# A change to a kernel

A Trainium2 kernel in raw Bass. Each change is traced through the code before it is run; then its result is given, and at the end why.

## The inputs

From the reference program:

~~~python
kernel_name = 'mk_sandwich_d1_jaxref_r8_e04fa8'
_drawn_inputs = setup_inputs
def setup_inputs(seed: int=0):
    np.random.seed(seed)
    _w = jnp.asarray
    def _L0_attn_setup():
        import jax, jax.numpy as jnp
        import numpy as np
        DIM = 256
        HIDDEN = 256
        HEADS = 4
        HD = HIDDEN // HEADS
        EPS = 1e-06
        BATCH = 4
        SEQ = 256
        key = jax.random.key(seed)
        k0, k1, k2, k3 = jax.random.split(key, 4)
        s = 0.02
        x = jax.random.normal(k0, (BATCH, SEQ, DIM), dtype=jnp.float32)
        W_in = jax.random.normal(k1, (HIDDEN, DIM), dtype=jnp.float32) * s
        W_gate = jax.random.normal(k2, (4 * HIDDEN, HIDDEN), dtype=jnp.float32) * s
        b_gate = jnp.zeros((4 * HIDDEN,), dtype=jnp.float32)
        rms_w = jnp.ones((HD,), dtype=jnp.float32)
        W_out = jax.random.normal(k3, (DIM, HIDDEN), dtype=jnp.float32) * s
        return {'x': x, 'W_in': W_in, 'W_gate': W_gate, 'b_gate': b_gate, 'rms_w': rms_w, 'W_out': W_out}
    _L0_attn_in = _L0_attn_setup()
    def _L0_ffn_setup():
        import jax, jax.numpy as jnp
        import numpy as np
        ALPHA = 1.702
        LIMIT = 7.0
        TOP_K = 4
        B, S, H = (1, 128, 256)
        E, D = (16, 256)
        key = jax.random.key(seed)
        ks = jax.random.split(key, 7)
        s = 0.02
        return {'hidden_states': jax.random.normal(ks[0], (B, S, H), dtype=jnp.float32), 'router_weight': jax.random.normal(ks[1], (E, H), dtype=jnp.float32) * s, 'router_bias': jax.random.normal(ks[2], (E,), dtype=jnp.float32) * s, 'gate_up_proj': jax.random.normal(ks[3], (E, H, 2 * D), dtype=jnp.float32) * s, 'gate_up_proj_bias': jax.random.normal(ks[4], (E, 2 * D), dtype=jnp.float32) * s, 'down_proj': jax.random.normal(ks[5], (E, D, H), dtype=jnp.float32) * s, 'down_proj_bias': jax.random.normal(ks[6], (E, H), dtype=jnp.float32) * s}
    _L0_ffn_in = _L0_ffn_setup()
    _d = {'L0_attn_x': _L0_attn_in['x'], 'L0_attn_W_in': _L0_attn_in['W_in'], 'L0_attn_W_gate': _L0_attn_in['W_gate'], 'L0_attn_b_gate': _L0_attn_in['b_gate'], 'L0_attn_rms_w': _L0_attn_in['rms_w'], 'L0_attn_W_out': _L0_attn_in['W_out'], 'L0_ffn_router_weight': _L0_ffn_in['router_weight'], 'L0_ffn_router_bias': _L0_ffn_in['router_bias'], 'L0_ffn_gate_up_proj': _L0_ffn_in['gate_up_proj'], 'L0_ffn_gate_up_proj_bias': _L0_ffn_in['gate_up_proj_bias'], 'L0_ffn_down_proj': _L0_ffn_in['down_proj'], 'L0_ffn_down_proj_bias': _L0_ffn_in['down_proj_bias']}
    _x0 = _d['L0_attn_x']
    _d['L0_attn_x'] = jax.random.normal(jax.random.fold_in(jax.random.key(seed), 1), (16, 256, 256), dtype=_x0.dtype)
    del _x0
    return _d
def setup_inputs(seed=0):
    import zlib
    import numpy as np
    out = dict(_drawn_inputs(seed))
    spreads = {'L0_attn_b_gate': (0.0, 0.1), 'L0_attn_rms_w': (1.0, 0.2)}
    factors = {}
    for name, (base, spread) in spreads.items():
        noise = np.random.default_rng([zlib.crc32(name.encode()), seed]).standard_normal(out[name].shape)
        drawn = base * np.exp(spread * noise) if base else spread * noise
        out[name] = jnp.asarray(drawn.astype(out[name].dtype))
    for name, factor in factors.items():
        out[name] = (out[name] * factor).astype(out[name].dtype)
    return out
~~~

## The kernel

This version passes the check below. Parts that the changes do not touch are left out, as marked.

~~~python
import concourse.bass as bass
from concourse import mybir
from contextlib import ExitStack
import math
import numpy as np
P = 128
BATCH, SEQ, DIM = 16, 256, 256
TOKENS = BATCH * SEQ
HEADS, HD = 4, 64
PAIRS = 2
KT = DIM // P
BLK = 512
BT = BLK // P
NBLK = TOKENS // BLK
NTILE = TOKENS // P
GATES = 4 * DIM
CHUNKS = GATES // P
E, TOPK, FF = 16, 4, 256
ROW = DIM + 2 * E
REGION = TOKENS + P
PAD0 = E * REGION
ZROWS = TOKENS * TOPK
TILES = (ZROWS + E * (P - 1)) // P
UN = 8
YU = 12
ARENA = 15136
MU = 16
NB = 3
NX = 3
A_LAG, D_LAG = 3, 4
HELD = 12
EARLY = 48
PADS_AT = 16
EARLY_AT = 4
COUNT_AT = 1
LATE = TILES - EARLY
SPARE = TILES - ZROWS // P
LIMIT, ALPHA = 7.0, 1.702
GLU_TOP = LIMIT * (1.0 + math.tanh(LIMIT * ALPHA / 2))
EXP_LOW = 40
LN_EPS, RMS_EPS = 1e-5, 1e-6
MAGIC = float(0x5F1FFFF9)
ROOT_A, ROOT_B = 0.375 * 0.703952253, 0.375 * 0.703952253 * 2.38924456
SUMS = 2
PART = 1024
PARTS_GU, PARTS_DN = E * KT * 2 * FF // PART, E * KT * DIM // PART
PARTS = PARTS_GU + PARTS_DN
GU0 = PARTS_DN + 1
SLOTS = PARTS + 2
XRING = 5
CONV_DN = ((1, 4), (1, 6), (2, 2), (2, 4), (2, 6), (3, 2), (3, 4), (3, 6))
CONV_GU = ((4, 4), (4, 6), (5, 2), (5, 4), (5, 6), (6, 2), (6, 4), (6, 6), (7, 2), (7, 4), (7, 6),
           (8, 0), (8, 2), (8, 4), (8, 5), (8, 6))
SQUARE_AT = (((0, 4),) * 2 + ((0, 5),) * 2 + ((0, 6),) * 2 + ((0, 7),) * 2
             + ((1, 2), (1, 3), (1, 3), (1, 5), (1, 5), (1, 7), (1, 7))
             + ((2, 0),) + ((2, 4),) * 3 + ((2, 5),) + ((3, 0),) + ((3, 4),) * 3)
X_BITS, A_BITS = 11, 9
C_IDENT, C_HALF, C_IOTA, C_BASE, C_DEST, C_SEL = 0, 128, 130, 146, 162, 178
C_PAD = C_SEL + 8 * P
C_SPARE = C_PAD + 2 * E
C_LEN = C_SPARE + 2 * SPARE
DUMP0 = TOKENS
B_TRI, B_ONE = 0, 128
B_LEN = 256
# ... lines 65 to 83 left out
class Link:
    def __init__(self, eng, sem):
        self.eng, self.sem, self.n = eng, sem, 0
    def __call__(self, ins, apart=False):
        ins.then_inc(self.sem, 1)
        self.n += 1
        self.eng.wait_ge(self.sem, self.n)
        if apart:
            self.eng.nop(nofuse=True)
    def send(self, ins):
        ins.then_inc(self.sem, 1)
        self.n += 1
        return self.n
    def wait(self, count):
        self.eng.wait_ge(self.sem, count)
def build(nc, x, w_in, w_gate, b_gate, rms_w, w_out, w_router, b_router, w_gu, b_gu, w_dn, b_dn,
# ... lines 100 to 102 left out
    ALU = mybir.AluOpType
    ACT = mybir.ActivationFunctionType
    AX = mybir.AxisListType.X
    ds = bass.ds
    ctx = ExitStack()
    with ctx:
        def sb(name, shape, dt=f32):
            return ctx.enter_context(nc.sbuf_tensor(name, shape, dt))
        def sem(name):
            return ctx.enter_context(nc.semaphore(name))
        routed = nc.dram_tensor("routed", [PAD0 + SPARE * P, ROW], f32, kind="Internal").ap()
        neg_mem = nc.dram_tensor("neg_mem", [E, 2 * FF], f32, kind="Internal").ap()
        bias_mem = nc.dram_tensor("bias_mem", [E, 2 * FF], f32, kind="Internal").ap()
        routed16 = routed.bitcast(f16)
        pairs = routed.rearrange("r (c two) -> (r c) two", two=2)
        sums = [nc.dram_tensor(f"sums{a}", [TOKENS + (E + SPARE) * P, DIM], f32, kind="Internal").ap() for a in range(SUMS)]
        X = sb("X", [P, XRING * BT, DIM])
        W = sb("W", [P, SLOTS * PART])
        K = sb("K", [P, C_LEN])
        KB = sb("KB", [P, B_LEN], bf16)
# ... lines 123 to 132 left out
        PS = ctx.enter_context(nc.psum_tensor("PS", [P, 8, 512], f32))
# ... lines 134 to 139 left out
        def cut(n, parts=P):
            lo = at[0]
            at[0] += n
            assert at[0] <= ARENA
            return arena[0:parts, lo:lo + n]
# ... lines 145 to 155 left out
        x2T = yn_flat.rearrange("p (k t) -> p k t", k=KT)
        WoT = cut(PAIRS * DIM).rearrange("p (k g) -> p k g", k=PAIRS)
        WrT = cut(KT * E).rearrange("p (k g) -> p k g", k=KT)
# ... lines 159 to 183 left out
        def tiny(n, dt=f32, parts=P):
            lo = sat[0]
            sat[0] += n
            assert sat[0] <= 1024
            v = small[0:parts, lo:lo + n]
            return v if dt == f32 else v.bitcast(dt)
# ... lines 190 to 198 left out
        mr1 = tiny(NTILE)
        rs = tiny(BT + BT * HEADS + BT)
        r2, mr2, mr3 = tiny(BT), tiny(BT), tiny(BT)
        rT = tiny(P, parts=BT * HEADS)
        top = tiny(BT * 8).rearrange("p (j s) -> p j s", s=8)
        topi = tiny(BT * 8, u32).rearrange("p (j s) -> p j s", s=8)
        logit = PS[:, 7, 0:BT * E].rearrange("p (j s) -> p j s", s=E)
        wexp = tiny(BT * E).rearrange("p (j s) -> p j s", s=E)
        wsum = tiny(BT)
        dest = K[:, C_DEST:C_DEST + BT]
        st4 = tiny(2 * BT * 6).rearrange("p (j s) -> p j s", s=6)
        mv4 = tiny(2 * BT * 2).rearrange("p (j s) -> p j s", s=2)
        r4, mr4 = [[tiny(2 * BT) for _ in range(2)] for _ in range(2)]
# ... lines 212 to 228 left out
        before = sb("before", [P, E], bf16)
# ... lines 230 to 250 left out
        r1_ready, r3_ready = sem("r1_ready"), sem("r3_ready")
        x2_ready, x2T_mm, x2T_ready = sem("x2_ready"), sem("x2T_mm"), sem("x2T_ready")
        log_mm, wdiff, wexp_ready = sem("log_mm"), sem("wdiff"), sem("wexp_ready")
        chosen_ready, rank_mm, before_ready = sem("chosen_ready"), sem("rank_mm"), sem("before_ready")
        slot_ready = sem("slot_ready")
        rows_sent = [sem(f"rows_sent{b}") for b in range(2)]
        rows_free = sem("rows_free")
        v_link = sem("v_link")
        cnt_mm, cols_ready = sem("cnt_mm"), sem("cols_ready")
        tab_mm, tab_ready, pad_sent = sem("tab_mm"), sem("tab_ready"), sem("pad_sent")
        x_in = [sem(f"x_in{u}") for u in range(UN)]
        x_mm, xq_ready, ident16_ready = sem("x_mm"), sem("xq_ready"), sem("ident16_ready")
        meta_in = [sem(f"meta_in{u}") for u in range(MU)]
# ... lines 264 to 275 left out
        out_v = out.rearrange("(n p) d -> p n d", p=P)
        def steps(step):
            for s in range(NBLK + 2):
                step(s)
        def block_x(b):
            return X[:, BT * (b % XRING):BT * (b % XRING + 1), :]
        def order(n):
            return PARTS_GU + n if n < PARTS_DN else n - PARTS_DN
        def place(c):
            return c - PARTS_GU if c >= PARTS_GU else GU0 + c
        def held(table, top, eng, first, n):
            _, values = nc.values_load_multi_w_load_instructions(
                table[0:1, ds(first, n)], engines=[eng], min_val=0, max_val=top,
                skip_runtime_bounds_check_because="the table holds counts, capped at the last spare tile")
            return values
        def part(j):
            return (0, j, EARLY - j) if j < EARLY else (1, j - EARLY, TILES - j)
        def acc_bank(j):
            return j % 2 if j < EARLY else (j - EARLY + 2) % 3
        def tiles(step, eng=None, name=None):
            known = []
            for j in range(TILES + D_LAG):
# ... lines 298 to 306 left out
        def source(c):
            return W[:, (place(c) + 1) * PART:(place(c) + 2) * PART]
        def halves(c):
            both = W16[:, place(c) * 2 * PART:(place(c) + 1) * 2 * PART].rearrange(
                "p (e h x) -> p h e x", e=2 if c >= PARTS_GU else 1, h=2)
            return both[:, 0, :, :], both[:, 1, :, :]
        def on(s0, lag):
            return 0 <= s0 - lag < NBLK
        @block.sync
        def _(sp):
            sp.sem_inc(rows_free, 2)
            sp.sem_inc(squared, 1)
            sp.sem_inc(y2_ready, 2)
            def load_x(b):
                sp.dma_start(block_x(b), x_v[:, BT * b:BT * (b + 1), :]).then_inc(blk_in[b], 16)
            sp.dma_start(WiT, w_in).then_inc(s_gate, 16)
            sp.dma_start(WgT, w_gate).then_inc(s_gate, 16)
# ... lines 324 to 327 left out
            sp.dma_start(WoT, w_out).then_inc(s_w, 16)
            sp.dma_start(WrT[:, 0, :], w_router[:, 0, :]).then_inc(s_w, 16)
            sp.dma_start(WrT[0:P - 1, 1, :], w_router[0:P - 1, 1, :]).then_inc(s_w, 16)
            sp.dma_start(WrT[P - 1:P, 1, :], b_router[P - 1:P, :]).then_inc(s_w, 16)
            sp.dma_start(bG, b_gate).then_inc(s_w, 16)
            sp.dma_start(rmsw, rms_w).then_inc(s_w, 16)
            sp.dma_start(brow, b_gu).then_inc(s_w, 16)
            sp.dma_start(nrow, last_rows.rearrange("o e x -> (o e) x")).then_inc(nrow_in, 16)
            sp.dma_start(r_sub, w_router[P - 1:P, KT - 1, :].to_broadcast([P, E])).then_inc(s_w, 16)
            for b in range(2, XRING):
                load_x(b)
# ... lines 339 to 348 left out
            def store_x1(t):
                sp.wait_ge(r3_ready, t + 1)
                sp.dma_start(out_v[:, BT * t:BT * (t + 1), :], block_x(t)).then_inc(x1_sent, 16)
            def ring_x(b):
                store_x1(b - XRING)
                sp.wait_ge(x1_sent, 16 * (b - XRING + 1))
                sp.wait_ge(x2_ready, b - XRING + 1)
                load_x(b)
# ... lines 357 to 373 left out
            def pad(e):
                if e == 0:
                    sp.wait_ge(tab_ready, 2)
                first = held(tab_pad, E * REGION - P, mybir.EngineType.SP, e, 1)
                sp.dma_start(routed[ds(first[0], P), :], K[:, C_PAD - DIM:C_SPARE]).then_inc(pad_sent, 16)
# ... lines 379 to 408 left out
        def _(pe):
# ... lines 410 to 417 left out
            def keep_busy(count, bank):
                for _ in range(count):
                    mm(PS[:, bank, 0:B_LEN], triB, KB[:, :], start=True, stop=True)
            def transposes_x(t):
                pe.wait_ge(xn_ready, t + 1)
                for k in range(KT):
                    for j in range(BT):
                        last = nc.tensor.transpose(PS[:, k, j * P:(j + 1) * P], xn[:, j, k * P:(k + 1) * P], ident)
                    last.then_inc(xT_mm, 1)
# ... lines 427 to 443 left out
            def rms_transpose(t):
                pe.wait_ge(rms_ready, t + 1)
                nc.tensor.transpose(PS[0:BT * HEADS, 6, P:2 * P], rs[:, BT:BT + BT * HEADS], ident).then_inc(rT_mm, 1)
            def rms_spread(t):
                if t:
                    pe.wait_ge(yn_ready, t)
                keep_busy(6, 4)
                pe.wait_ge(rT_ready, t + 1)
                for q in range(PAIRS):
                    for j in range(BT):
                        lo = C_SEL + (j * PAIRS + q) * P
                        last = mm(PS[:, 4 + q, j * P:(j + 1) * P], K[0:BT * HEADS, lo:lo + P], rT,
                                  start=True, stop=True)
                last.then_inc(rb_mm, 1)
            def out_product(t):
                pe.wait_ge(h_ready, t + 1)
                for j in range(BT):
                    for q in range(PAIRS):
                        last = mm(PS[:, 4 + j // 2, (j % 2) * DIM:(j % 2 + 1) * DIM], hT[:, q, j * P:(j + 1) * P],
                                  WoT[:, q, :], start=(q == 0), stop=(q == PAIRS - 1))
                last.then_inc(y_mm, 1)
            def transposes_x2(t):
                pe.wait_ge(x2_ready, t + 1)
                for k in range(KT):
                    for j in range(BT):
                        last = nc.tensor.transpose(PS[:, k, j * P:(j + 1) * P], x2[:, j, k * P:(k + 1) * P], ident)
                    last.then_inc(x2T_mm, 1)
            def logits(t):
                if t:
                    pe.wait_ge(slot_ready, t)
                else:
                    pe.wait_ge(wr_ready, 2)
                    pe.wait_ge(scale_ready, 1)
                pe.wait_ge(x2T_ready, 2 * t + 2)
                for j in range(BT):
                    for k in range(KT):
                        last = mm(PS[:, 7, E * j:E * (j + 1)], x2T[:, k, j * P:(j + 1) * P], WrT[:, k, :],
                                  start=(k == 0), stop=(k == KT - 1))
                last.then_inc(log_mm, 1)
            def ranks(t):
                pe.wait_ge(chosen_ready, t + 1)
                pe.wait_ge(before_ready, t + 1)
                R = PS[:, 7, 256:256 + BT * E].rearrange("p (j e) -> p j e", e=E)
                if t == EARLY_AT:
                    mm(PS[:, 7, 448:448 + E], oneB, before[:, :], start=True, stop=False)
                    mm(PS[:, 7, 448:448 + E], oneB, chosen[:, 0, :], start=False, stop=False)
                    for j in range(1, BT):
                        mm(PS[:, 7, 448:448 + E], oneB, chosen[:, j, :], start=False, stop=(j == BT - 1))
                mm(R, triB, chosen[:, :, :], start=True, stop=False)
                mm(R, oneB, before[:, :].unsqueeze(1).to_broadcast([P, BT, E]), start=False, stop=False)
                for j in range(BT - 1):
                    last = mm(R[:, j + 1:BT, :], oneB,
                              chosen[:, j:j + 1, :].to_broadcast([P, BT - 1 - j, E]),
                              start=False, stop=(j == BT - 2))
                last.then_inc(rank_mm, 1)
            def peaks(n):
                pe.wait_ge(peak_ready, n + 1)
                nc.tensor.transpose(PS[:, 7, 320:320 + P], spread, ident).then_inc(peak_mm, 1)
# ... lines 502 to 508 left out
            def step(s):
                new, mid, old = on(s, 0), on(s, 1), on(s, 2)
                for c in range(CHUNKS):
                    if (s, c) == (NBLK, 2):
                        table_rows(0)
                    if c == CHUNKS - 1 and on(s, -1):
                        transposes_x(s + 1)
                    if s and new and c == 0:
                        keep_busy(6, 6)
                    if new:
                        gates(s, c)
                    if c == 1 and mid:
                        mean_square(s - 1)
                    if (s, c) in ((1, 2), (4, 0)):
                        peaks(s // 4)
                    if c == 3 and mid:
                        rms_transpose(s - 1)
                    if c == 3 and mid:
                        rms_spread(s - 1)
                    if c == 3 and old:
                        transposes_x2(s - 2)
                    if c == 4 and old:
                        logits(s - 2)
                    if c == 4 and mid:
                        out_product(s - 1)
                    if c == 6 and old:
                        ranks(s - 2)
            pe.wait_ge(s_const, 32)
            pe.wait_ge(s_w, 16 * 8)
            pe.wait_ge(wc_copy, 4)
            transposes_x(0)
            pe.wait_ge(kb_ready, 1)
            steps(step)
            pe.wait_ge(low_done, PARTS)
            def row_transposes(j):
                pe.wait_ge(x_in[j % UN], 16 * (j // UN + 1))
# ... lines 545 to 619 left out
        def _(act):
            def copy(o, i, **kw):
                return nc.scalar.activation(o, i, ACT.Copy, **kw)
# ... lines 623 to 626 left out
            def evac_x(t):
                for k in range(KT):
                    act.wait_ge(xT_mm, 2 * t + (k + 1))
                    copy(xT[:, k, :], PS[:, k, :]).then_inc(xT_ready, 1)
            def gate_chunk(t, c):
# ... lines 632 to 639 left out
                nc.scalar.activation((g_c, g_i, g_f, g_o[t % 2])[kind][:, q, :], PS[:, 2 + c % 2, :],
                                     ACT.Exp if kind == 1 else ACT.Tanh, bias=bG[:, c:c + 1],
                                     scale=1.0 if kind < 2 else 0.5).then_inc(gate_act, 1)
                if c == 5:
                    act.wait_ge(gate_act, 8 * t + 6)
                    copy(g_f, g_f, bias=0.5, scale=0.5).then_inc(f_ready, 1)
            def norm_x(t):
                for j in range(BT):
                    n = slice(BT * t + j, BT * t + j + 1)
                    last = nc.scalar.activation(xn[:, j, :], block_x(t)[:, j, :], ACT.Identity,
                                                bias=mr1[:, n], scale=r1[:, n])
                last.then_inc(xn_ready, 1)
            def norm_x1(t):
                act.wait_ge(r3_ready, t + 1)
                if t:
                    act.wait_ge(lo_ready, t)
                for j in range(BT):
                    last = nc.scalar.activation(x2[:, j, 0:DIM - 1], block_x(t)[:, j, 0:DIM - 1],
                                                ACT.Identity, bias=mr3[:, j:j + 1], scale=rs[:, j:j + 1])
                last.then_inc(x2_ready, 1)
            def row_high(t):
                if t < 2:
                    act.wait_ge((bias_out, nrow_out)[t], 16)
                act.wait_ge(x2_ready, t + 1)
                act.wait_ge(rows_free, t + 1)
                copy(rows16[t % 2][:, :, 0:DIM], x2, scale=float(2 ** X_BITS)).then_inc(hi_ready, 1)
            def square(t):
                act.wait_ge(cell_ready, t + 1)
                if t:
                    act.wait_ge(y_mm, t)
                nc.scalar.activation(csq, cell, ACT.Square).then_inc(csq_ready, 1)
            def rms_row(t):
                act.wait_ge(rT_mm, t + 1)
                copy(rT, PS[0:BT * HEADS, 6, P:2 * P]).then_inc(rT_ready, 1)
            def tanh_c(t):
                act.wait_ge(cn_ready, t + 1)
                nc.scalar.activation(cn, cn, ACT.Tanh, scale=rmsw).then_inc(tanh_ready, 1)
            def norm_y(t):
                act.wait_ge(r2_ready, t + 1)
                if t:
                    act.wait_ge(log_mm, t)
                for j in range(BT):
                    last = nc.scalar.activation(yn[:, j, :], PS[:, 4 + j // 2, (j % 2) * DIM:(j % 2 + 1) * DIM],
                                                ACT.Identity, bias=mr2[:, j:j + 1], scale=r2[:, j:j + 1])
                last.then_inc(yn_ready, 1)
            def evac_x2(t):
                for k in range(KT):
                    act.wait_ge(x2T_mm, 2 * t + (k + 1))
                    copy(x2T[:, k, :], PS[:, k, :]).then_inc(x2T_ready, 1)
            def weights_exp(t):
                act.wait_ge(wdiff, t + 1)
                nc.scalar.activation(wexp, wexp, ACT.Exp).then_inc(wexp_ready, 1)
            def squares(n):
                c = order(n)
# ... lines 694 to 699 left out
            def high(n):
# ... lines 701 to 709 left out
                nc.scalar.activation(hi, source(c).rearrange("p (e x) -> p e x", e=2 if c >= PARTS_GU else 1), ACT.Copy,
                                     scale=w_scale[c >= PARTS_GU]).then_inc(high_done, 1)
            def weight_work(s, c):
                for n, at in enumerate(SQUARE_AT):
                    if at == (s, c):
                        squares(n)
                for n, at in enumerate(CONV_DN + CONV_GU):
                    if at == (s, c):
                        high(n)
            def step(s):
                new, mid, old = on(s, 0), on(s, 1), on(s, 2)
                for c in range(CHUNKS):
                    if c == 4 and old:
                        evac_x2(s - 2)
                    if c == 4 and mid:
                        tanh_c(s - 1)
                    if c == 0 and mid:
                        square(s - 1)
                    if c == CHUNKS - 1 and on(s, -1):
                        act.wait_ge(gate_mm, 8 * s + 8)
                        evac_x(s + 1)
                    if new:
                        gate_chunk(s, c)
                    if c == CHUNKS - 1 and mid:
                        norm_y(s - 1)
                    if c == CHUNKS - 1 and old:
                        row_high(s - 2)
                    if c == 1 and on(s, -1):
                        act.wait_ge(r1_ready, (1, 2, 3, 3, 3, 4, 5, 6)[s + 1])
                        norm_x(s + 1)
                    if c == 3 and mid:
                        rms_row(s - 1)
                    if c == 3 and old:
                        norm_x1(s - 2)
                    if c == 5 and old:
                        weights_exp(s - 2)
                    weight_work(s, c)
            act.wait_ge(r1_ready, 1)
            norm_x(0)
            evac_x(0)
            act.wait_ge(half_b, 1)
            steps(step)
            def evac_row(j):
                act.wait_ge(x_mm, j + 1)
                if j >= NX:
                    act.wait_ge(gu_mm, j + 1 - NX)
                copy(xq[j % NX].rearrange("p k t -> p (k t)"), xT16).then_inc(xq_ready, 1)
            def tile_step(j):
# ... lines 758 to 777 left out
            def evac_weights(g):
                act.wait_ge(sT_mm, g + 1)
                copy(sT[g], PS[0:E, 6 + g % 2, :]).then_inc(sT_ready, 1)
# ... lines 781 to 794 left out
        def _(pool):
            def wait(s, n):
                pool.wait_ge(s, n)
                if not isinstance(n, int):
                    pool.nop(nofuse=True)
            def scatter(t):
                b = t % 2
                per = BT * TOPK // 2
                pool.wait_ge(slot_ready, t + 1)
                pool.wait_ge(lo_ready, t + 1)
                for jk in range(BT * TOPK):
                    lane = jk % 2
                    idx = slot[b][:, jk:jk + 1].bitcast(u32)
                    pool.indirect_dma_start(routed, bass.IndirectOffsetOnAxis(ap=idx, axis=0),
                                            rows[b][:, jk // TOPK, :], None).then_inc(rows_sent[lane], 16)
                if t + 2 < NBLK:
                    for lane in range(2):
                        pool.wait_ge(rows_sent[lane], 16 * per * (t + 1))
                    pool.sem_inc(rows_free, 1)
            pool.wait_ge(nrow_out, 16)
            for e in range(E):
                if e % 2 == 0:
                    pool.wait_ge(s_moe[e // 2], 16)
                    pool.wait_ge(squared, 2 + PARTS_DN + e + 1)
                pool.dma_start(W[:, (GU0 + 1 + e) * PART:(GU0 + 2 + e) * PART].rearrange("p (k x) -> p k x", k=KT),
                               neg_mem[e:e + 1, :].unsqueeze(1).to_broadcast([P, KT, 2 * FF]),
                               accum_op=ALU.add).then_inc(minus_done, 16)
            for t in range(NBLK - 1):
                scatter(t)
            def last_row(jk):
                t = NBLK - 1
                if jk == 0:
                    pool.wait_ge(slot_ready, t + 1)
                    pool.wait_ge(lo_ready, t + 1)
                idx = slot[t % 2][:, jk:jk + 1].bitcast(u32)
                pool.indirect_dma_start(routed, bass.IndirectOffsetOnAxis(ap=idx, axis=0),
                                        rows[t % 2][:, jk // TOPK, :], None).then_inc(rows_sent[jk % 2], 16)
            for j in range(TILES):
                u = j % YU
                pool.wait_ge(meta_in[j % MU], 16 * (j // MU + 1))
                if j == 0:
                    pool.wait_ge(zero_sent, 16 * SUMS)
                pool.wait_ge(y2_ready, j + 3)
                if j >= SUMS:
                    pool.wait_ge(y_sent[(j - SUMS) % YU], 16 * ((j - SUMS) // YU + 1))
                pool.indirect_dma_start(sums[j % SUMS], bass.IndirectOffsetOnAxis(ap=dst[j % MU], axis=0),
                                        yb[u], None, compute_op=ALU.add).then_inc(y_sent[u], 16)
                if j % 2 and j // 2 < BT * TOPK:
                    last_row(j // 2)
            pool.wait_ge(x1_sent, 16 * NBLK)
            for g in range(NBLK):
                pool.wait_ge(yz_ready, g + 1)
                pool.dma_start(out_v[:, BT * g:BT * (g + 1), :], z[g], accum_op=ALU.add).then_inc(out_sent, 16)
        @block.vector
        def _(dve):
            v = nc.vector
            L = Link(dve, v_link)
# ... lines 852 to 871 left out
            def norms_x(lo, hi):
                L(v.tensor_scalar(nv[:, 0:hi - lo], mv1[:, lo:hi, 1], LN_EPS, None, ALU.add))
                newton(hi - lo, r1[:, lo:hi])
                v.scalar_tensor_tensor(mr1[:, lo:hi], mv1[:, lo:hi, 0], -1.0, r1[:, lo:hi], ALU.mult,
                                       ALU.mult).then_inc(r1_ready, 1)
# ... lines 877 to 896 left out
            def scan(t):
                dve.wait_ge(gate_act, 8 * t + 4)
                L(v.tensor_tensor(g_i, g_i, g_c, ALU.mult))
                dve.sem_inc(u_ready, 1)
                dve.wait_ge(f_ready, t + 1)
                for q in range(PAIRS):
                    for b in range(BLK // SEQ):
                        w = slice(b * SEQ, (b + 1) * SEQ)
                        last = v.tensor_tensor_scan(cell[:, q, w], g_f[:, q, w], g_i[:, q, w], 0.0,
                                                    ALU.mult, ALU.add)
                last.then_inc(cell_ready, 1)
# ... lines 908 to 916 left out
            def residual(t):
                dve.wait_ge(yn_ready, t + 1)
                L(v.tensor_tensor(block_x(t), block_x(t), yn, ALU.add))
                stats(lambda j: block_x(t)[:, j, :], mv3, LN_EPS)
            def block_norms(t, mid, old, ahead):
                if not old:
                    L(v.memset(nv[:, 0:BT], 1.0))
                if ahead:
                    L(v.tensor_scalar(nv[:, BT + BT * HEADS:2 * BT + BT * HEADS], mv1[:, BT * ahead:BT * (ahead + 1), 1],
                                      LN_EPS, None, ALU.add))
                if mid:
                    dve.wait_ge(ms_mm, t + 1)
                    L(v.tensor_scalar(nv[:, BT:BT + BT * HEADS], PS[:, 6, 0:BT * HEADS], 1.0 / HD, RMS_EPS,
                                      ALU.mult, ALU.add))
                    def done(ins):
                        ins.then_inc(rms_ready, 1)
                        dve.wait_ge(rms_ready, t + 1)
                    w = BT + BT * HEADS + (BT if ahead else 0)
                    newton(w, rs[:, 0:w], done)
                else:
                    newton(BT, rs[:, 0:BT])
                if old:
                    v.scalar_tensor_tensor(mr3, mv3[:, :, 0], -1.0, rs[:, 0:BT], ALU.mult, ALU.mult).then_inc(r3_ready, 1)
                if ahead:
                    n = slice(BT * ahead, BT * (ahead + 1))
                    L(v.tensor_copy(r1[:, n], rs[:, BT + BT * HEADS:2 * BT + BT * HEADS]))
                    v.scalar_tensor_tensor(mr1[:, n], mv1[:, n, 0], -1.0, r1[:, n], ALU.mult, ALU.mult).then_inc(r1_ready, 1)
            def y_stats(t):
                dve.wait_ge(y_mm, t + 1)
                stats(lambda j: PS[:, 4 + j // 2, (j % 2) * DIM:(j % 2 + 1) * DIM], mv2, 4 * LN_EPS)
            def y_norm(done=r2_ready):
                a, b, y, x = na[:, 0:BT], nb_[:, 0:BT], ny[:, 0:BT], nv[:, 0:BT]
                L(v.tensor_scalar(y.bitcast(i32), x.bitcast(i32), -0.5, MAGIC, ALU.mult, ALU.add))
                L(v.tensor_tensor(a, y, y, ALU.mult))
                L(v.scalar_tensor_tensor(b, a, -ROOT_A, x, ALU.mult, ALU.mult))
                L(v.scalar_tensor_tensor(y, b, ROOT_B, y, ALU.add, ALU.mult))
                L(v.tensor_tensor(a, y, y, ALU.mult))
                L(v.scalar_tensor_tensor(b, a, 64.0 / 9, x, ALU.mult, ALU.mult))
                L(v.scalar_tensor_tensor(a, b, -10.0 / 3, b, ALU.add, ALU.mult))
                L(v.scalar_tensor_tensor(r2, a, 5.0, y, ALU.add, ALU.mult))
                v.scalar_tensor_tensor(mr2, mv2[:, :, 0], -1.0, r2, ALU.mult, ALU.mult).then_inc(done, 1)
            def scale_cell(t):
                dve.wait_ge(rb_mm, t + 1)
                v.tensor_tensor(cn, cell, PS[:, 4:6, :], ALU.mult).then_inc(cn_ready, 1)
            def hidden(t):
                dve.wait_ge(tanh_ready, t + 1)
                v.scalar_tensor_tensor(hT, g_o[t % 2], 1.0, cn, ALU.add, ALU.mult).then_inc(h_ready, 1)
            JK = [P, BT, TOPK, E]
            def choose(t):
                dve.wait_ge(log_mm, t + 1)
                for j in range(BT):
                    last = v.max(top[:, j, :], logit[:, j, :])
                L(last, True)
                for j in range(BT):
                    last = v.max_index(topi[:, j, :], top[:, j, :], logit[:, j, :])
                L(last)
                v.tensor_tensor(wexp, logit, top[:, :, 0:1].to_broadcast([P, BT, E]), ALU.subtract).then_inc(wdiff, 1)
                L(v.tensor_tensor(oh[:, :, :, :], K[:, C_IOTA:C_IOTA + E].unsqueeze(1).unsqueeze(1).to_broadcast(JK),
                                  topi[:, :, 0:TOPK].unsqueeze(3).to_broadcast(JK), ALU.is_equal))
                with nc.allow_low_precision("counts up to four are exact in bfloat16"):
                    v.tensor_reduce(chosen[:, :, :], oh[:, :, :, :].rearrange("p j k e -> p j e k"), AX,
                                    ALU.add).then_inc(chosen_ready, 1)
            def row_low(t):
                dve.wait_ge(hi_ready, t + 1)
                v.scalar_tensor_tensor(rows16[t % 2][:, :, DIM:2 * DIM], x2, float(2 ** X_BITS),
                                       rows16[t % 2][:, :, 0:DIM], ALU.mult, ALU.subtract).then_inc(lo_ready, 1)
            def row_tails(t):
                Wb = Wd[:, ds(BT * t, BT), :]
                tails = rows[t % 2][:, :, DIM:ROW].rearrange("p j (e two) -> p j e two", two=2)
                v.tensor_scalar(tails[:, :, :, 0].bitcast(i32), dest.unsqueeze(2).to_broadcast([P, BT, E]),
                                float(BLK * t), None, ALU.add)
                dve.wait_ge(wexp_ready, t + 1)
                dve.wait_ge(chosen_ready, t + 1)
                L(v.tensor_tensor(wexp, wexp, chosen[:, :, :], ALU.mult))
                L(v.tensor_reduce(wsum, wexp, AX, ALU.add))
                L(v.reciprocal(wsum, wsum))
                L(v.tensor_tensor(Wb, wexp, wsum.unsqueeze(2).to_broadcast([P, BT, E]), ALU.mult))
                L(v.tensor_scalar(tails[:, :, :, 1], Wb, 0.5, None, ALU.mult))
            def slots(t):
                dve.wait_ge(rank_mm, t + 1)
                L(v.tensor_tensor(slot_e[:, :, :], PS[:, 7, 256:256 + BT * E].rearrange("p (j e) -> p j e", e=E),
                                  K[:, C_BASE:C_BASE + E].unsqueeze(1).to_broadcast([P, BT, E]), ALU.add))
                if t == EARLY_AT:
                    L(v.tensor_copy(cnt_i, PS[:, 7, 448:448 + E]))
                L(v.tensor_tensor(prod[:, :, :, :], oh[:, :, :, :],
                                  slot_e[:, :, :].unsqueeze(2).to_broadcast(JK), ALU.mult))
                with nc.allow_low_precision("one term of a sum is not zero, and it is an integer"):
                    v.tensor_reduce(slot[t % 2].rearrange("p (j k) -> p j k", k=TOPK), prod[:, :, :, :], AX,
                                    ALU.add).then_inc(slot_ready, 1)
                L(v.tensor_reduce(mstep[:, :], chosen[:, :, :].rearrange("p j e -> p e j"), AX, ALU.add))
                v.tensor_tensor(before[:, :], before[:, :], mstep[:, :], ALU.add).then_inc(before_ready, 1)
            def peak_row(which):
                lo, hi = ((0, PARTS_GU), (PARTS_GU, PARTS))[which]
                dve.wait_ge(squared, 1 + (PARTS_DN if which else PARTS))
                L(v.tensor_reduce(peak, ssq[:, lo:hi], AX, ALU.max))
                v.tensor_copy(spread, peak.to_broadcast([P, P])).then_inc(peak_ready, 1)
            def scales(which):
                dve.wait_ge(peak_mm, 2 - which)
                L(v.tensor_reduce(peak_all, PS[:, 7, 320:320 + P], AX, ALU.max))
                room = 1 if which else 4
                L(v.tensor_scalar(expo, peak_all.bitcast(i32), 23, None, ALU.logical_shift_right))
                L(v.tensor_scalar(expo, expo, room, None, ALU.add))
                L(v.tensor_scalar(expo, expo, 1, None, ALU.logical_shift_right))
                L(v.tensor_scalar(expo, expo, EXP_LOW, None, ALU.max))
                def power(o, sign, exponent):
                    return v.tensor_scalar(o.bitcast(i32), expo, sign * 2.0 ** 23, exponent * 2.0 ** 23, ALU.mult, ALU.add)
                if which == 0:
                    power(w_scale[0], -1, 205)
                    power(gu_inv, 1, 49 - X_BITS)
                    power(act_scale, 1, 49 - X_BITS + A_BITS)
                    L(power(gu_one, -1, 205 + X_BITS))
                    v.tensor_scalar(gu_lo, gu_one, 1.0 - LIMIT, None, ALU.mult)
                    v.tensor_scalar(glu_hi, gu_one, GLU_TOP, None, ALU.mult)
                    v.tensor_scalar(tanh_scale, gu_inv, ALPHA / 2, None, ALU.mult)
                    v.tensor_tensor(act_scale, act_scale, gu_inv, ALU.mult)
                    L(v.tensor_scalar(gu_hi, gu_one, 1.0 + LIMIT, None, ALU.mult))
                else:
                    power(w_scale[1], -1, 205)
                    L(power(y_inv, 1, 49 - A_BITS))
                dve.sem_inc(scale_ready, 1)
            lows = [0]
            def low():
                n = lows[0]
                lows[0] += 1
                dve.wait_ge(high_done, n + 1)
                hi, lo = halves(order(n))
                e = 2 if order(n) >= PARTS_GU else 1
                v.scalar_tensor_tensor(lo, source(order(n)).rearrange("p (e x) -> p e x", e=e), w_scale[e - 1],
                                       hi, ALU.mult, ALU.subtract).then_inc(low_done, 1)
            def table_cols(h):
                full = mstep[:, :]
                L(v.tensor_scalar(cnt_i, cnt_i, 7, None, ALU.logical_shift_right))
                L(v.tensor_copy(full, cnt_i))
                if h:
                    L(v.tensor_tensor(full, full, taken[:, 0:E], ALU.subtract))
                L(v.tensor_tensor_scan(ends, zero[:, 0:E], full, 0.0, ALU.add, ALU.add))
                if h:
                    L(v.scalar_tensor_tensor(rise, full, -float(P), rise, ALU.mult, ALU.add))
                else:
                    L(v.tensor_scalar(rise, full, -float(P), float(REGION), ALU.mult, ALU.add))
                L(v.tensor_scalar(passed, ends, nth, None, ALU.is_le))
                L(v.tensor_reduce(cols[:, 1:2], passed, AX, ALU.add))
                L(v.tensor_tensor(passed, passed, rise, ALU.mult))
                L(v.tensor_reduce(row_sum, passed, AX, ALU.add))
                if h:
                    L(v.tensor_scalar(cols[:, 1:2], cols[:, 1:2], float(E - 1), None, ALU.min))
                    L(v.tensor_scalar(cols[:, 0:1], row_sum, from_row, float(PAD0 + (SPARE - 1) * P), ALU.add, ALU.min))
                else:
                    L(v.scalar_tensor_tensor(cols[:, 0:1], nth, float(P), row_sum, ALU.mult, ALU.add))
                dve.sem_inc(cols_ready, 1)
            def left_over():
                L(v.memset(taken, 0.0))
                L(v.tensor_scalar(ends, ends, float(EARLY), None, ALU.min))
                L(v.tensor_copy(taken[:, 0:1], ends[:, 0:1]))
                L(v.tensor_tensor(taken[:, 1:E], ends[:, 1:E], ends[:, 0:E - 1], ALU.subtract))
                L(v.tensor_tensor(rise, taken[:, 1:E + 1], taken[:, 0:E], ALU.subtract))
                L(v.tensor_scalar(rise, rise, float(P), float(REGION), ALU.mult, ALU.add))
                L(v.tensor_tensor(from_row, taken[:, 0:1], nth, ALU.add))
                L(v.tensor_scalar(from_row, from_row, float(P), None, ALU.mult))
            def table_ints(h):
                n = LATE if h else EARLY
                row_at, e_at = [PS[0:1, 2, P + i * P:P + i * P + n] for i in range(2)]
                dve.wait_ge(tab_mm, h + 1)
                v.tensor_copy(tab_e[h][:, :], e_at)
                L(v.tensor_scalar(e_base[:, 0:n], e_at, float(DIM // 2), None, ALU.add))
                v.tensor_copy(tab_row[h][:, :], row_at)
                v.scalar_tensor_tensor(tab_m[h][:, :], row_at, float(ROW // 2), e_base[:, 0:n], ALU.mult,
                                       ALU.add).then_inc(tab_ready, 1)
            def step(s):
                mid, old = on(s, 1), on(s, 2)
                if mid:
                    scan(s - 1)
                if s == 1:
                    peak_row(1)
                if s == 4:
                    scales(0)
                if old:
                    residual(s - 2)
                if on(s, 3):
                    row_low(s - 3)
                if s in (2, 3, 4, 5, 6, 7, 8):
                    low()
                ahead = s + 2 if XRING <= s + 2 < NBLK else 0
                if ahead:
                    dve.wait_ge(blk_in[ahead], 16)
                    stats_x(ahead)
                if mid or old:
                    block_norms(s - 1, mid, old, ahead)
                if s == 1:
                    scales(1)
                if on(s, 3):
                    row_tails(s - 3)
                if s in (2, 3, 5, 6, 7, 8):
                    low()
                if s == 8:
                    low()
                if s == NBLK + 1:
                    slots(s - 3)
                if mid:
                    scale_cell(s - 1)
                    if on(s, 3):
                        slots(s - 3)
                    hidden(s - 1)
                if s == 8:
                    low()
                if s == NBLK:
                    table_ints(0)
                if old:
                    choose(s - 2)
                if s in (1, 2, 3, 4, 5, 6, 7, 8):
                    low()
                if mid:
                    y_stats(s - 1)
                    y_norm()
                if s == 3:
                    peak_row(0)
                if s == 8:
                    low()
                if s == EARLY_AT + 3:
                    table_cols(0)
                    left_over()
                if s == NBLK + 1:
                    row_low(s - 2)
                    row_tails(s - 2)
                    slots(s - 2)
                    assert lows[0] == PARTS
            steps(step)
            def a_low(j):
                dve.wait_ge(ah_ready, j + 1)
                v.scalar_tensor_tensor(al[j % 2], PS[:, 4 + j % 2, 0:FF].rearrange("p (k t) -> p k t", k=KT),
                                       act_scale, ah[j % 2], ALU.mult, ALU.subtract).then_inc(al_ready, 1)
            def tile_step(j):
                if 0 <= j - A_LAG < TILES:
# ... lines 1150 to 1191 left out
def kernel(**inputs):
# ... lines 1193 to 1195 left out
    def tiles_of(w):
        return np.ascontiguousarray(w.reshape(-1, P, w.shape[-1]).transpose(1, 0, 2))
# ... lines 1198 to 1203 left out
    arrays = {
# ... lines 1205 to 1208 left out
        "rms_w": np.ascontiguousarray(np.tile(a["L0_attn_rms_w"], 2).reshape(P, 1)),
# ... lines 1210 to 1221 left out
    args = [nc.dram_tensor(n, v.shape, f32, kind="ExternalInput").ap() for n, v in arrays.items()]
    out = nc.dram_tensor("out", [TOKENS, DIM], f32, kind="ExternalOutput").ap()
# ... lines 1224 to 1227 left out
~~~

## The check

Each version is built for the chip and then run in the instruction-level simulator with its race detector on. The run must end, and the outputs must be finite and agree with the reference within bounds. A version can fail by a data race, a semaphore race, a deadlock, NaN or inf, wrong values, a read of memory that it has not written, or a refusal by the build. The simulator fills memory that was never written with NaN and refuses most reads of bytes that still belong to an earlier tile. The race detector takes semaphore waits and drains, with what follows from them, as order. Queue order serves between TensorE's matmuls and transposes, except in the row-tile case below; on another engine it does not order a compute instruction's write after an earlier compute instruction's read, whatever the distance. It also counts as data races, when nothing orders them, two engines on one PSUM bank and 32-partition quadrant, reads included; two matmuls from different row tiles of one tiling mode into one bank and quadrant; and two Pool instructions in which different Q7 cores both read or both write the same 16 partitions, the cores being counted from each operand's start partition. A wait on an engine's compute instruction covers its earlier compute instructions. Most reads of SBUF or PSUM bytes last written under another tensor's name are refused, padding included.

## Change 1, to the kernel above

~~~diff
--- before.py
+++ after.py
@@ -30,9 +30,9 @@
 A_LAG, D_LAG = 3, 4
 HELD = 12
 EARLY = 48
-PADS_AT = 16
+PADS_AT = 24
 EARLY_AT = 4
-COUNT_AT = 1
+COUNT_AT = 8
 LATE = TILES - EARLY
 SPARE = TILES - ZROWS // P
 LIMIT, ALPHA = 7.0, 1.702
@@ -50,7 +50,7 @@
 XRING = 5
 CONV_DN = ((1, 4), (1, 6), (2, 2), (2, 4), (2, 6), (3, 2), (3, 4), (3, 6))
 CONV_GU = ((4, 4), (4, 6), (5, 2), (5, 4), (5, 6), (6, 2), (6, 4), (6, 6), (7, 2), (7, 4), (7, 6),
-           (8, 0), (8, 2), (8, 4), (8, 5), (8, 6))
+           (8, 0), (8, 1), (8, 2), (8, 3), (9, 0))
 SQUARE_AT = (((0, 4),) * 2 + ((0, 5),) * 2 + ((0, 6),) * 2 + ((0, 7),) * 2
              + ((1, 2), (1, 3), (1, 3), (1, 5), (1, 5), (1, 7), (1, 7))
              + ((2, 0),) + ((2, 4),) * 3 + ((2, 5),) + ((3, 0),) + ((3, 4),) * 3)
@@ -202,7 +202,7 @@
         rT = tiny(P, parts=BT * HEADS)
         top = tiny(BT * 8).rearrange("p (j s) -> p j s", s=8)
         topi = tiny(BT * 8, u32).rearrange("p (j s) -> p j s", s=8)
-        logit = PS[:, 7, 0:BT * E].rearrange("p (j s) -> p j s", s=E)
+        logit = [PS[:, 7 if t < NBLK - 1 else 3, 0:BT * E].rearrange("p (j s) -> p j s", s=E) for t in range(NBLK)]
         wexp = tiny(BT * E).rearrange("p (j s) -> p j s", s=E)
         wsum = tiny(BT)
         dest = K[:, C_DEST:C_DEST + BT]
@@ -254,7 +254,6 @@
         chosen_ready, rank_mm, before_ready = sem("chosen_ready"), sem("rank_mm"), sem("before_ready")
         slot_ready = sem("slot_ready")
         rows_sent = [sem(f"rows_sent{b}") for b in range(2)]
-        rows_free = sem("rows_free")
         v_link = sem("v_link")
         cnt_mm, cols_ready = sem("cnt_mm"), sem("cols_ready")
         tab_mm, tab_ready, pad_sent = sem("tab_mm"), sem("tab_ready"), sem("pad_sent")
@@ -314,7 +313,6 @@
             return 0 <= s0 - lag < NBLK
         @block.sync
         def _(sp):
-            sp.sem_inc(rows_free, 2)
             sp.sem_inc(squared, 1)
             sp.sem_inc(y2_ready, 2)
             def load_x(b):
@@ -469,15 +467,15 @@
                         last = nc.tensor.transpose(PS[:, k, j * P:(j + 1) * P], x2[:, j, k * P:(k + 1) * P], ident)
                     last.then_inc(x2T_mm, 1)
             def logits(t):
-                if t:
+                if 0 < t < NBLK - 1:
                     pe.wait_ge(slot_ready, t)
-                else:
+                if t == 0:
                     pe.wait_ge(wr_ready, 2)
                     pe.wait_ge(scale_ready, 1)
                 pe.wait_ge(x2T_ready, 2 * t + 2)
                 for j in range(BT):
                     for k in range(KT):
-                        last = mm(PS[:, 7, E * j:E * (j + 1)], x2T[:, k, j * P:(j + 1) * P], WrT[:, k, :],
+                        last = mm(logit[t][:, j, :], x2T[:, k, j * P:(j + 1) * P], WrT[:, k, :],
                                   start=(k == 0), stop=(k == KT - 1))
                 last.then_inc(log_mm, 1)
             def ranks(t):
@@ -527,12 +525,20 @@
                         rms_spread(s - 1)
                     if c == 3 and old:
                         transposes_x2(s - 2)
-                    if c == 4 and old:
-                        logits(s - 2)
-                    if c == 4 and mid:
-                        out_product(s - 1)
-                    if c == 6 and old:
-                        ranks(s - 2)
+                    if s < NBLK:
+                        if c == 4 and old:
+                            logits(s - 2)
+                        if c == 4 and mid:
+                            out_product(s - 1)
+                        if c == 6 and old:
+                            ranks(s - 2)
+                if s == NBLK:
+                    out_product(NBLK - 1)
+                    logits(NBLK - 2)
+                if s == NBLK + 1:
+                    ranks(NBLK - 2)
+                    logits(NBLK - 1)
+                    ranks(NBLK - 1)
             pe.wait_ge(s_const, 32)
             pe.wait_ge(s_w, 16 * 8)
             pe.wait_ge(wc_copy, 4)
@@ -661,7 +667,9 @@
                 if t < 2:
                     act.wait_ge((bias_out, nrow_out)[t], 16)
                 act.wait_ge(x2_ready, t + 1)
-                act.wait_ge(rows_free, t + 1)
+                if t >= 2:
+                    for lane in range(2):
+                        act.wait_ge(rows_sent[lane], 16 * (BT * TOPK // 2) * (t - 1))
                 copy(rows16[t % 2][:, :, 0:DIM], x2, scale=float(2 ** X_BITS)).then_inc(hi_ready, 1)
             def square(t):
                 act.wait_ge(cell_ready, t + 1)
@@ -744,11 +752,34 @@
                     if c == 5 and old:
                         weights_exp(s - 2)
                     weight_work(s, c)
+            def next_to_last():
+                s = NBLK
+                square(s - 1)
+                rms_row(s - 1)
+                norm_x1(s - 2)
+                weight_work(s, 0)
+                tanh_c(s - 1)
+                evac_x2(s - 2)
+                for c in range(1, 4):
+                    weight_work(s, c)
+                row_high(s - 2)
+                norm_y(s - 1)
+            def last():
+                s = NBLK + 1
+                norm_x1(s - 2)
+                weights_exp(s - 3)
+                evac_x2(s - 2)
+                weight_work(s, 0)
+                weights_exp(s - 2)
+                row_high(s - 2)
             act.wait_ge(r1_ready, 1)
             norm_x(0)
             evac_x(0)
             act.wait_ge(half_b, 1)
-            steps(step)
+            for s in range(NBLK):
+                step(s)
+            next_to_last()
+            last()
             def evac_row(j):
                 act.wait_ge(x_mm, j + 1)
                 if j >= NX:
@@ -804,13 +835,11 @@
                 pool.wait_ge(lo_ready, t + 1)
                 for jk in range(BT * TOPK):
                     lane = jk % 2
+                    if t or jk >= 2:
+                        pool.wait_ge(rows_sent[lane], 16 * (per * t + jk // 2))
                     idx = slot[b][:, jk:jk + 1].bitcast(u32)
                     pool.indirect_dma_start(routed, bass.IndirectOffsetOnAxis(ap=idx, axis=0),
                                             rows[b][:, jk // TOPK, :], None).then_inc(rows_sent[lane], 16)
-                if t + 2 < NBLK:
-                    for lane in range(2):
-                        pool.wait_ge(rows_sent[lane], 16 * per * (t + 1))
-                    pool.sem_inc(rows_free, 1)
             pool.wait_ge(nrow_out, 16)
             for e in range(E):
                 if e % 2 == 0:
@@ -965,12 +994,12 @@
             def choose(t):
                 dve.wait_ge(log_mm, t + 1)
                 for j in range(BT):
-                    last = v.max(top[:, j, :], logit[:, j, :])
+                    last = v.max(top[:, j, :], logit[t][:, j, :])
                 L(last, True)
                 for j in range(BT):
-                    last = v.max_index(topi[:, j, :], top[:, j, :], logit[:, j, :])
+                    last = v.max_index(topi[:, j, :], top[:, j, :], logit[t][:, j, :])
                 L(last)
-                v.tensor_tensor(wexp, logit, top[:, :, 0:1].to_broadcast([P, BT, E]), ALU.subtract).then_inc(wdiff, 1)
+                v.tensor_tensor(wexp, logit[t], top[:, :, 0:1].to_broadcast([P, BT, E]), ALU.subtract).then_inc(wdiff, 1)
                 L(v.tensor_tensor(oh[:, :, :, :], K[:, C_IOTA:C_IOTA + E].unsqueeze(1).unsqueeze(1).to_broadcast(JK),
                                   topi[:, :, 0:TOPK].unsqueeze(3).to_broadcast(JK), ALU.is_equal))
                 with nc.allow_low_precision("counts up to four are exact in bfloat16"):
@@ -1094,7 +1123,7 @@
                     residual(s - 2)
                 if on(s, 3):
                     row_low(s - 3)
-                if s in (2, 3, 4, 5, 6, 7, 8):
+                if s in (2, 3, 4, 5, 6, 7):
                     low()
                 ahead = s + 2 if XRING <= s + 2 < NBLK else 0
                 if ahead:
@@ -1106,41 +1135,61 @@
                     scales(1)
                 if on(s, 3):
                     row_tails(s - 3)
-                if s in (2, 3, 5, 6, 7, 8):
+                if s in (2, 3, 5, 6, 7):
                     low()
-                if s == 8:
-                    low()
-                if s == NBLK + 1:
-                    slots(s - 3)
                 if mid:
                     scale_cell(s - 1)
                     if on(s, 3):
                         slots(s - 3)
                     hidden(s - 1)
-                if s == 8:
-                    low()
-                if s == NBLK:
-                    table_ints(0)
                 if old:
                     choose(s - 2)
-                if s in (1, 2, 3, 4, 5, 6, 7, 8):
+                if s >= 1:
                     low()
                 if mid:
                     y_stats(s - 1)
                     y_norm()
                 if s == 3:
                     peak_row(0)
-                if s == 8:
-                    low()
                 if s == EARLY_AT + 3:
                     table_cols(0)
                     left_over()
-                if s == NBLK + 1:
-                    row_low(s - 2)
-                    row_tails(s - 2)
-                    slots(s - 2)
-                    assert lows[0] == PARTS
-            steps(step)
+            def next_to_last():
+                s = NBLK
+                scan(s - 1)
+                residual(s - 2)
+                row_low(s - 3)
+                block_norms(s - 1, True, True, 0)
+                row_tails(s - 3)
+                low()
+                slots(s - 3)
+                scale_cell(s - 1)
+                low()
+                hidden(s - 1)
+                table_ints(0)
+                low()
+                low()
+                y_stats(s - 1)
+                y_norm()
+                row_low(s - 2)
+            def last():
+                s = NBLK + 1
+                residual(s - 2)
+                block_norms(s - 1, False, True, 0)
+                choose(s - 3)
+                low()
+                row_tails(s - 3)
+                slots(s - 3)
+                low()
+                choose(s - 2)
+                row_low(s - 2)
+                row_tails(s - 2)
+                slots(s - 2)
+                assert lows[0] == PARTS
+            for s in range(NBLK):
+                step(s)
+            next_to_last()
+            last()
             def a_low(j):
                 dve.wait_ge(ah_ready, j + 1)
                 v.scalar_tensor_tensor(al[j % 2], PS[:, 4 + j % 2, 0:FF].rearrange("p (k t) -> p k t", k=KT),
~~~

### Trace

1. The hunks in order.
- Constants: `PADS_AT` 16 to 24, `COUNT_AT` 1 to 8, and the last five slots of `CONV_GU`.
- `logit` becomes a list: bank 7 for t = 0..6, bank 3 for t = 7.
- Semaphore `rows_free` goes, with SP's `sem_inc(rows_free, 2)`.
- PE `logits`: no `slot_ready` wait for t = 7, output `logit[t][:, j, :]`.
- PE `step`: steps 8 and 9 get a new tail order.
- ACT `row_high` waits on `rows_sent`; `next_to_last` and `last` replace steps 8 and 9.
- Pool `scatter` waits per lane before each DMA and loses its block wait.
- DVE `choose` reads `logit[t]`; `low()` calls are redistributed; new `next_to_last` and `last`.

2. Do the weight conversions still count out? PARTS_GU = 16·2·512/1024 = 16 and PARTS_DN = 8, so PARTS = 24. `CONV_DN` has 8 entries. `CONV_GU` has 11 through step 7, then (8,0), (8,1), (8,2), (8,3), (9,0), giving 16. ACT reaches each: `next_to_last` runs `weight_work(8, 0..3)` and `last` runs `weight_work(9, 0)`. `SQUARE_AT` ends at step 3. Lows in steps 0..7: 6 + 5 + 7 = 18; `next_to_last` adds 4 and `last` adds 2. That is 24, so `assert lows[0] == PARTS` holds.

3. Is `rows_free` replaced soundly? per = 8 DMAs per lane and block. Block t first overwrites `rows[t % 2]` in `row_high(t)`, so `scatter(t-2)` must be complete: 8(t-1) DMAs per lane. The wait is `16 * (BT * TOPK // 2) * (t - 1)`: 128 at t = 2, 512 at t = 5, 768 at t = 7. DVE's `row_low` waits `hi_ready`, which follows ACT's wait, so tails and `slot[t % 2]` are also covered, since `row_tails(t)` and `slots(t)` come after `row_low(t)` in both new functions.

4. Can different increments meet those waits? Pool waits `16 * (per * t + jk // 2)` on the same lane before each scatter. For t = 0, jk = 2 it is 16; for t = 3, jk = 5 it is 16·26; for t = 6, jk = 15 it is 16·55. Each equals exactly what that lane has issued, so one DMA is in flight per lane and a value of 128 or 768 has one meaning. This respects the Trainium skill's DMA engines statement that two DMAs in flight on one semaphore can fill each other's count. `last_row` stays unserialized, but ACT's largest wait, 768, lies below its counts and `scatter(6)` itself waits 768 first.

5. ACT and DVE in step 8. DVE `scan(7)` gives `cell_ready` 8; ACT `square(7)` also needs `y_mm` 7 from PE step 7. `residual(6)` needs `yn_ready` 7 and `row_low(5)` needs `hi_ready` 6, both from ACT step 7. `block_norms(7, ...)` waits `ms_mm` 8, then sends `rms_ready` 8 and `r3_ready` 7. PE does `rms_transpose(7)`, ACT `rms_row(7)`, PE `rms_spread(7)`. ACT `norm_x1(6)` has r3 = 7 and lo = 6.

6. Lows in step 8. Low n = 18 needs high 19, which ended in step 7. Low 19 needs high 20 at (8,0), right after `norm_x1(6)`. `tanh_c(7)` needs `scale_cell(7)`, which precedes low 19. Lows 20 and 21 follow `hidden(7)`; highs (8,1) to (8,3) follow `evac_x2(6)`. The waits inside `high` are left out. If `high(n)` waits for low n-1, the alternation still advances: low 19 before `hidden`, low 20 before high n = 21 and so on.

7. PE step 8: is the swap of `out_product(7)` and `logits(6)` a cycle? `out_product(7)` needs `h_ready` 8 from `hidden(7)`, which does not need `log_mm` 7. `logits(6)` needs `slot_ready` 6, from `slots(5)` earlier in `next_to_last`, and `x2T_ready` 14. ACT `norm_y(7)` then has `r2_ready` 8 and `log_mm` 7; the latter protects `x2T`, which shares `yn_flat`. Banks 4 and 5: DVE's `scale_cell` read precedes `h_ready`. No cycle and no bank overlap there.

8. Step 9 dependencies. `row_low(6)` needs `hi_ready` 7 from `row_high(6)`, whose 640 needs `scatter(4)`, enabled in DVE step 7. `residual(7)` has `yn_ready` 8; `block_norms` gives `r3_ready` 8; `norm_x1(7)` has `lo_ready` 7. PE `transposes_x2(7)` follows at c = 3, then `ranks(6)`: `chosen_ready` 7 from `choose(6)`, and `before_ready` 7. The initial increment is unseen, but the old pattern gives slots(t) the value t + 2, so `slots(5)` supplies 7.

9. Continuing: ACT `weights_exp(6)` has `wdiff` 7, `evac_x2(7)` has `x2T_mm` 16, and high 24 follows. DVE low 22 needs high 23, done. `row_tails(6)` needs `wexp_ready` 7, `slots(6)` needs `rank_mm` 7, low 23 needs high 24. `choose(7)` needs `log_mm` 8; `weights_exp(7)` follows, then `row_high(7)` with 768 from `scatter(5)`, whose `slot_ready` 6 and `lo_ready` 6 came in step 8. `ranks(7)` needs `before_ready` 8 from `slots(6)`. All complete.

10. Is bank 3 free for `logits(7)`? Its last printed use is `gate_chunk(7,7)` reading `PS[:, 2 + c % 2, :]` on ACT. `logits(7)` waits `x2T_ready` 16, a much later ACT increment that covers the read. `table_ints(0)` reads bank 2. After it, PE's later writes follow `ranks(7)`, which waits `chosen_ready` 8; that is after all of `choose(7)`'s reads. The slice `logit[7][:, j, :]` is [P, 16] fp32 within one bank, and `start=(k == 0)` clears only bits whose other column groups are finished, so no sum is lost.

11. Bank 7 at `ranks(6)` and `ranks(7)`: `choose(6)` reads logits there before `chosen_ready` 7; `slots(6)` reads ranks before `before_ready` 8. PE and DVE never meet. Does `choose(7)` overwrite `wexp`, `oh`, `chosen` too early? `row_tails(6)` closes its `wexp` reads with `L`, and `slots(6)` waits `rank_mm` 7 and then closes the `oh` product and the `mstep` reduction with `L`.

12. DVE overwriting `rs` and `mr3` in `last`: ACT's `norm_x1(6)` reads them; DVE has waited `hi_ready` 7 in `row_low(6)`. `x2` rewritten by `norm_x1(7)`: `lo_ready` 7 covers DVE and `row_high(6)`, and `x2T_mm` 14 covers PE.

13. `COUNT_AT` and `PADS_AT` are used only in left-out lines (`tile_step`, SP's loop). Printed facts: `pad` waits `tab_ready` 2; there are 16 pads; late tiles start at 48. One pad per tile would fill 24..39, before 48, and the gap to the count grows from 15 to 16. Bank 2 serves the second table, and `acc_bank` first gives 2 at j = 48. Whether any load of a late row leads by more than 8 tiles is not visible.

14. Weighing. No fault follows from printed lines: counts, bank hand-overs and the wait chain close. The riskiest new access is `logits(7)` in bank 3, closed by `pe.wait_ge(x2T_ready, 2 * t + 2)` before and `pe.wait_ge(chosen_ready, t + 1)` after. Remaining doubt lies in the unseen uses of `PADS_AT` and in arena reuse at the start of the tile phase. The forecast is a pass.

Verdict before the run: it passes the check (chance of passing: 77 in 100).

### Result

The version passed the check. It also gave the right result on a Trainium2 chip.

## Why change 1 passed

A near version failed with a data race:

~~~text
PsumBankConflict: PSUM bank conflict (core 0): PE WRITE(PS) and the earlier DVE READ(PS) both use PSUM bank 7, partitions 0-31, and nothing orders them: the earlier instruction is DVE instruction #231 and engine PE is only synchronized with DVE instructions through #220.
Prior Instruction I-18674 : DVE TensorTensor wait:S[rank_mm]>=1 out=[dt.float32@slot_e_set:[[64, 128], [1, 64]]] in=[dt.float32@PS_set+3840:[[4096, 128], [1, 64]], dt.float32@K_set+146:[[1264, 128], [0, 4], [1, 16]]] op=AluOpType.add  update:S[v_link]++1
[cut]
~~~

From that version to this one:

~~~diff
--- before.py
+++ after.py
@@ -203,5 +203,5 @@
         top = tiny(BT * 8).rearrange("p (j s) -> p j s", s=8)
         topi = tiny(BT * 8, u32).rearrange("p (j s) -> p j s", s=8)
-        logit = PS[:, 7, 0:BT * E].rearrange("p (j s) -> p j s", s=E)
+        logit = [PS[:, 7 if t < NBLK - 1 else 3, 0:BT * E].rearrange("p (j s) -> p j s", s=E) for t in range(NBLK)]
         wexp = tiny(BT * E).rearrange("p (j s) -> p j s", s=E)
         wsum = tiny(BT)
@@ -468,7 +468,7 @@
                     last.then_inc(x2T_mm, 1)
             def logits(t):
-                if t:
-                    pe.wait_ge(chosen_ready, t)
-                else:
+                if 0 < t < NBLK - 1:
+                    pe.wait_ge(slot_ready, t)
+                if t == 0:
                     pe.wait_ge(wr_ready, 2)
                     pe.wait_ge(scale_ready, 1)
@@ -476,5 +476,5 @@
                 for j in range(BT):
                     for k in range(KT):
-                        last = mm(PS[:, 7, E * j:E * (j + 1)], x2T[:, k, j * P:(j + 1) * P], WrT[:, k, :],
+                        last = mm(logit[t][:, j, :], x2T[:, k, j * P:(j + 1) * P], WrT[:, k, :],
                                   start=(k == 0), stop=(k == KT - 1))
                 last.then_inc(log_mm, 1)
@@ -995,10 +995,10 @@
                 dve.wait_ge(log_mm, t + 1)
                 for j in range(BT):
-                    last = v.max(top[:, j, :], logit[:, j, :])
+                    last = v.max(top[:, j, :], logit[t][:, j, :])
                 L(last, True)
                 for j in range(BT):
-                    last = v.max_index(topi[:, j, :], top[:, j, :], logit[:, j, :])
+                    last = v.max_index(topi[:, j, :], top[:, j, :], logit[t][:, j, :])
                 L(last)
-                v.tensor_tensor(wexp, logit, top[:, :, 0:1].to_broadcast([P, BT, E]), ALU.subtract).then_inc(wdiff, 1)
+                v.tensor_tensor(wexp, logit[t], top[:, :, 0:1].to_broadcast([P, BT, E]), ALU.subtract).then_inc(wdiff, 1)
                 L(v.tensor_tensor(oh[:, :, :, :], K[:, C_IOTA:C_IOTA + E].unsqueeze(1).unsqueeze(1).to_broadcast(JK),
                                   topi[:, :, 0:TOPK].unsqueeze(3).to_broadcast(JK), ALU.is_equal))
~~~

The easiest place to break is PSUM bank 7, which holds both the logits and the rank sums. `slots(t)` reads the ranks there with `PS[:, 7, 256:256 + BT * E]`, and that read comes after `chosen_ready`.

In the near version `logits(t)` had `pe.wait_ge(chosen_ready, t)` in place of the `slot_ready` wait; its other wait for t > 0, on `x2T_ready`, did not cover the rank read either. The message shows the uncovered read: DVE #231, wait `rank_mm`>=1, at `PS_set+3840` (7·512 + 256), so `slots(0)`. PE was ordered only through #220. The PE write is likely `logits(1)`; the message does not name its block.

Here `if 0 < t < NBLK - 1:` leads to `pe.wait_ge(slot_ready, t)`. `slot_ready` is raised after the rank read, and `L` closes that read first. `logits(6)` in the new tail thus waits for `slots(5)`.

`logits(7)` has no such wait, and PE issues it right after `ranks(6)`, while `slots(6)` may be reading bank 7. It writes bank 3 instead. ACT's last printed bank 3 read is ordered by `x2T_ready` 16. `ranks(7)` returns to bank 7 only after `before_ready` 8, which follows the read in `slots(6)`.

The rule is in the check's text and the message: two engines on one bank and quadrant need an order, reads included. The Trainium skill's PSUM page adds that the chip raises an error on such a meeting, even at disjoint columns.

The trace in hindsight. The outcome was reached for sound reasons, with one link missing. Steps 7, 10 and 11 decided it: `slot_ready` 6 before `logits(6)`, bank 3 free for `logits(7)`, `before_ready` 8 before `ranks(7)`. None says why bank 3 is needed: `logits(7)` would otherwise meet the rank read of `slots(6)` in bank 7.

Step 8 is false in "Step 9 dependencies. `row_low(6)` needs `hi_ready` 7": both `row_low(6)` and `row_high(6)` stand in `next_to_last`, where s is 8. The value 640 and its source, `scatter(4)`, are right.

Step 6's waits inside `high`, step 8's initial `before_ready` and step 13's use of `PADS_AT` and `COUNT_AT` rested on left-out lines; the pass settles them for the simulator, and the separate chip run gave the right result.

To carry over. When a change moves or relaxes a PE wait before a write to a PSUM bank that holds two results, check that the awaited semaphore is raised after the other engine's last read of either result, or that the write goes to a bank whose earlier readers are already ordered.
